# A change to a kernel

A Trainium2 kernel in raw Bass. Each change is traced through the code before it is run; then its result is given, and at the end why.

## The inputs

From the reference program:

~~~python
kernel_name = 'mk_dlrm_tower_d1_rec_r8_1dcc26'
~~~

The reference program's inputs, by name, type and shape:

~~~text
dense_ctx: float32 [512, 16]
ids: int32 [512, 32]
tbl_0: float32 [12500, 256]
tbl_1: float32 [1250, 256]
tbl_2: float32 [12500, 256]
tbl_3: float32 [1000, 256]
tbl_4: float32 [12500, 256]
tbl_5: float32 [1250, 256]
tbl_6: float32 [1250, 256]
tbl_7: float32 [1250, 256]
tbl_8: float32 [1250, 256]
tbl_9: float32 [12500, 256]
tbl_10: float32 [12500, 256]
tbl_11: float32 [1250, 256]
tbl_12: float32 [1000, 256]
tbl_13: float32 [1000, 256]
tbl_14: float32 [1250, 256]
tbl_15: float32 [1250, 256]
tbl_16: float32 [12500, 256]
tbl_17: float32 [12500, 256]
tbl_18: float32 [1250, 256]
tbl_19: float32 [1000, 256]
tbl_20: float32 [12500, 256]
tbl_21: float32 [1250, 256]
tbl_22: float32 [1250, 256]
tbl_23: float32 [1250, 256]
tbl_24: float32 [1000, 256]
tbl_25: float32 [1250, 256]
tbl_26: float32 [1250, 256]
tbl_27: float32 [1250, 256]
tbl_28: float32 [1000, 256]
tbl_29: float32 [1000, 256]
tbl_30: float32 [1000, 256]
tbl_31: float32 [1250, 256]
W_top1: float32 [512, 512]
b_top1: float32 [512]
W_top2: float32 [512, 256]
b_top2: float32 [256]
W_top3: float32 [256, 1]
~~~

## The kernel

This version passes the check below.

~~~python
from contextlib import ExitStack
import concourse.bass as bass
import numpy as np
from concourse import mybir
F32 = mybir.dt.float32
I32 = mybir.dt.int32
ALU = mybir.AluOpType
ACT = mybir.ActivationFunctionType
P = 128
B = 512
F = 32
D = 256
KD = D // P
CTX = 16
H1, H2 = 512, 256
KH1, KH2 = H1 // P, H2 // P
J = P // F
TILES = B // J
PAIRS = TILES // 2
UNIT = 8
UNITS = TILES // UNIT
RING = 8
XT_RING = 8
S = F // 2
Q = 4
MM = S // Q
N = 128
WARM = 14
FIRST = 4
BATCHES = [(0, 32), (32, 32), (64, 32), (96, 32)]
LAST = len(BATCHES) - 1
TURN = [(first + tiles) // 2 + 2 for first, tiles in BATCHES]
LAST_UNIT = UNITS - 1
LAST_PAIR = PAIRS - 1
CELLS = [(j, q) for j in range(J) for q in range(Q)]
DVE_CELLS, ACT_CELLS = CELLS[:9], CELLS[9:]
LAST_CELLS = [CELLS[:7], CELLS[7:13], CELLS[13:]]
LANE = np.arange(F)[:, None]
SLOT = np.arange(S)[None, :]
TAKES_UPPER = np.where(LANE < S, LANE >= SLOT, LANE - S < SLOT)
def ended_unit(p):
    return 2 * p // UNIT if (2 * p + 2) % UNIT == 0 else None
def samples(batch):
    first, tiles = BATCHES[batch]
    return slice(first * J, (first + tiles) * J)
def count(batch):
    return BATCHES[batch][1] * J
def dlrm_tower(nc, table, ids, eye, takes_upper, ctx_t, w1z, w1c, b1, w2, b2, w3, y):
    with ExitStack() as stack:
        def sbuf(name, shape, dt=F32):
            return stack.enter_context(nc.sbuf_tensor(name, shape, dt))
        def psum(name, shape):
            return stack.enter_context(nc.psum_tensor(name, shape, F32))
        def sem(name):
            return stack.enter_context(nc.semaphore(name))
        ids_sb = sbuf("ids_sb", [P, B // J + 1], I32)
        row_number = sbuf("row_number", [P, B // J], I32)
        rows = sbuf("rows", [P, RING, D])
        identity = sbuf("identity", [P, P])
        b1_sb = sbuf("b1_sb", [P, KH1])
        b2_sb = sbuf("b2_sb", [P, KH2])
        w3_sb = sbuf("w3_sb", [P, KH2])
        upper_sb = sbuf("upper_sb", [P, UNIT, S], I32)
        xt = sbuf("xt", [P, XT_RING, 2, KD, P])
        slots = sbuf("slots", [P, 2, UNIT, F])
        z = sbuf("z", [P, MM, B])
        ctx_sb = sbuf("ctx_sb", [CTX, B])
        w1c_sb = sbuf("w1c_sb", [CTX, H1])
        w1z_sb = sbuf("w1z_sb", [P, MM, H1])
        w2_sb = sbuf("w2_sb", [P, KH1, H2])
        h1_sb = sbuf("h1_sb", [P, KH1, N])
        h2_sb = sbuf("h2_sb", [P, KH2, N])
        y_sb = sbuf("y_sb", [1, B])
        xt_ps = [psum(f"xt_ps{i}", [P, 2, KD, P]) for i in range(2)]
        gram_ps = [psum(f"gram_ps{i}", [P, UNIT, J, F]) for i in range(2)]
        mlp_ps = [psum(f"mlp_ps{i}", [P, 4, N]) for i in range(2)]
        ids_loaded = sem("ids_loaded")
        identity_loaded = sem("identity_loaded")
        upper_loaded = sem("upper_loaded")
        ctx_loaded = sem("ctx_loaded")
        w1_loaded = sem("w1_loaded")
        b1_loaded = sem("b1_loaded")
        b2_loaded = sem("b2_loaded")
        w3_loaded = sem("w3_loaded")
        w2_loaded = sem("w2_loaded")
        numbered = sem("numbered")
        rows_landed = [sem(f"rows_landed{i}") for i in range(RING)]
        transposed = sem("pairs_transposed")
        xt_ready = [sem("xt_even_ready"), sem("xt_odd_ready")]
        last_xt_ready = [sem("xt_126_ready"), sem("xt_127_ready")]
        gram_ready = sem("gram_pairs_ready")
        blocks_ready = sem("blocks_ready")
        last_blocks_ready = sem("last_blocks_ready")
        slots_ready = sem("slots_ready")
        z_dve = sem("z_dve")
        z_act = sem("z_act")
        z_pool = sem("z_pool")
        h1_done = sem("h1_done")
        h1_ready = sem("h1_ready")
        h2_done = sem("h2_done")
        h2_ready = sem("h2_ready")
        y_done = sem("y_done")
        y_ready = sem("y_ready")
        y_stored = sem("y_stored")
        def h1_ps(batch, n):
            if batch == LAST and n < 2:
                return xt_ps[n][:, 0, 0, 0:count(batch)]
            if batch == LAST:
                return gram_ps[0][:, UNIT // 2 * (n - 2)].rearrange("p j f -> p (j f)")[:, 0:count(batch)]
            return mlp_ps[n % 2][:, n // 2, 0:count(batch)]
        def tile_ps(n):
            return xt_ps[0][:, 0] if n == TILES - 1 else xt_ps[n // 2 % 2][:, n % 2]
        def product_ps(n):
            if n >= 2 * LAST_PAIR:
                return mlp_ps[0][:, n % 2, :]
            return gram_ps[n // UNIT % 2][:, n % UNIT].rearrange("p j f -> p (j f)")
        def h2_ps(batch, n):
            return mlp_ps[n][:, 2, 0:count(batch)]
        def y_ps(batch):
            return mlp_ps[0][0:1, 3, 0:count(batch)]
        block = stack.enter_context(nc.Block())
        @block.sync
        def _(sp):
            sp.dma_start(ids_sb[:], ids).then_inc(ids_loaded, 16)
            sp.dma_start(identity[:], eye).then_inc(identity_loaded, 16)
            sp.wait_ge(transposed, 1)
            sp.dma_start(upper_sb[:], takes_upper).then_inc(upper_loaded, 16)
            sp.dma_start(ctx_sb[:], ctx_t).then_inc(ctx_loaded, 16)
            sp.dma_start(w1c_sb[:], w1c).then_inc(ctx_loaded, 16)
            sp.dma_start(w1z_sb[:], w1z).then_inc(w1_loaded, 16)
            sp.dma_start(b1_sb[:], b1).then_inc(b1_loaded, 16)
            sp.dma_start(w2_sb[:], w2.rearrange("(k p) n -> p k n", p=P)).then_inc(w2_loaded, 16)
            sp.dma_start(b2_sb[:], b2).then_inc(b2_loaded, 16)
            sp.dma_start(w3_sb[:], w3).then_inc(w3_loaded, 16)
            sp.wait_ge(y_ready, LAST + 1)
            sp.dma_start(y.rearrange("b o -> o b"), y_sb[:]).then_inc(y_stored, 16)
            sp.wait_ge(y_stored, 16)
        def spread(engine, copy, cells, done, u):
            engine.wait_ge(slots_ready, u + 1 if u < LAST_UNIT else u + 2)
            to = z[:].rearrange("p m (g j) -> p m g j", j=J)
            for j, q in cells:
                held = slots[F * j:F * j + F, u % 2, :, 0:S].rearrange("p g (m q) -> p m g q", q=Q)
                last = copy(to[F * q:F * q + F, :, UNIT * u:UNIT * (u + 1), j], held[:, :, :, q])
            last.then_inc(done, 1)
        @block.gpsimd
        def _(pool):
            for n in range(TILES):
                if n in (0, FIRST):
                    pool.wait_ge(numbered, 1 if n == 0 else 2)
                if n >= RING and n % 2 == 0:
                    pool.wait_ge(transposed, (n - RING) // 2 + 1)
                nc.gpsimd.indirect_dma_start(
                    rows[:, n % RING, :], None, table,
                    bass.IndirectOffsetOnAxis(ap=row_number[:, n:n + 1], axis=0),
                ).then_inc(rows_landed[n % RING], 16)
            spread(pool, nc.gpsimd.tensor_copy, LAST_CELLS[2], z_pool, LAST_UNIT)
        def copy_pair(engine, copy, p):
            if p >= XT_RING:
                engine.wait_ge(gram_ready, p - XT_RING + 1)
            engine.wait_ge(transposed, p + 1)
            copy(xt[:, p % XT_RING], xt_ps[p % 2][:]).then_inc(xt_ready[p % 2], 1)
        def copy_last(engine, copy, i):
            engine.wait_ge(gram_ready, LAST_PAIR - XT_RING + 1)
            engine.wait_ge(transposed, LAST_PAIR + 1 + i)
            copy(xt[:, LAST_PAIR % XT_RING, i], tile_ps(2 * LAST_PAIR + i)).then_inc(last_xt_ready[i], 1)
        def take_blocks(engine, copy, quadrants, u, tiles, pairs, done):
            engine.wait_ge(gram_ready, pairs)
            if u >= 2:
                engine.wait_ge(z_dve, u - 1)
                engine.wait_ge(z_act, u - 1)
            for j in quadrants:
                held = gram_ps[u % 2][F * j:F * j + F, tiles, j, :]
                if pairs == PAIRS:
                    held = mlp_ps[0][F * j:F * j + F, 0:2, :].rearrange("p g (j f) -> p g j f", j=J)[:, :, j, :]
                last = copy(slots[F * j:F * j + F, u % 2, tiles, :], held)
            last.then_inc(done, 1)
        ALL, FIRST_SIX, LAST_TWO = slice(0, UNIT), slice(0, UNIT - 2), slice(UNIT - 2, UNIT)
        @block.vector
        def _(dve):
            def take_upper(u, tiles, taken, times):
                dve.wait_ge(upper_loaded, 16)
                dve.wait_ge(taken, times)
                nc.vector.copy_predicated(slots[:, u % 2, tiles, 0:S], upper_sb[:, tiles, :],
                                          slots[:, u % 2, tiles, S:F]).then_inc(slots_ready, 1)
            def relu2(batch, n):
                dve.wait_ge(b2_loaded, 16)
                dve.wait_ge(h2_done, batch * KH2 + (n + 1))
                nc.vector.tensor_scalar(h2_sb[:, n, 0:count(batch)], h2_ps(batch, n), b2_sb[:, n:n + 1], 0.0,
                                        ALU.add, ALU.max).then_inc(h2_ready, 1)
            def keep_y(batch):
                dve.wait_ge(y_done, batch + 1)
                nc.vector.tensor_copy(y_sb[0:1, samples(batch)], y_ps(batch)).then_inc(y_ready, 1)
            def unit(u):
                take_blocks(dve, nc.vector.tensor_copy, (0, 1), u, ALL, UNIT // 2 * (u + 1), blocks_ready)
                take_upper(u, ALL, blocks_ready, 2 * (u + 1))
                spread(dve, nc.vector.tensor_copy, DVE_CELLS, z_dve, u)
            dve.wait_ge(ids_loaded, 16)
            for tiles in (slice(0, FIRST), slice(FIRST, TILES)):
                some = ids_sb[:, tiles]
                nc.vector.tensor_tensor(row_number[:, tiles], some, ids_sb[:, TILES:TILES + 1].broadcast_to(some.shape),
                                        ALU.add).then_inc(numbered, 1)
            for p in range(LAST_PAIR):
                if p % 2 == 0:
                    copy_pair(dve, nc.vector.tensor_copy, p)
                if p and ended_unit(p - 1) is not None:
                    unit(ended_unit(p - 1))
                for batch in range(LAST):
                    if p == TURN[batch] + KH1:
                        for n in range(KH2):
                            relu2(batch, n)
                    if p == TURN[batch] + KH1 + 1:
                        keep_y(batch)
            copy_last(dve, nc.vector.tensor_copy, 0)
            take_blocks(dve, nc.vector.tensor_copy, (0, 1), LAST_UNIT, FIRST_SIX, LAST_PAIR, blocks_ready)
            take_upper(LAST_UNIT, FIRST_SIX, blocks_ready, 2 * UNITS)
            take_blocks(dve, nc.vector.tensor_copy, (0, 1), LAST_UNIT, LAST_TWO, PAIRS, last_blocks_ready)
            take_upper(LAST_UNIT, LAST_TWO, last_blocks_ready, 2)
            spread(dve, nc.vector.tensor_copy, LAST_CELLS[0], z_dve, LAST_UNIT)
            for n in range(KH2):
                relu2(LAST, n)
            keep_y(LAST)
        @block.scalar
        def _(act):
            def relu1(batch, n):
                act.wait_ge(b1_loaded, 16)
                act.wait_ge(h1_done, batch * KH1 + (n + 1))
                nc.scalar.activation(h1_sb[:, n, 0:count(batch)], h1_ps(batch, n), ACT.Relu,
                                     bias=b1_sb[:, n:n + 1]).then_inc(h1_ready, 1)
            def unit(u):
                take_blocks(act, nc.scalar.copy, (2, 3), u, ALL, UNIT // 2 * (u + 1), blocks_ready)
                spread(act, nc.scalar.copy, ACT_CELLS, z_act, u)
            for p in range(LAST_PAIR):
                if p and ended_unit(p - 1) is not None:
                    unit(ended_unit(p - 1))
                if p % 2 == 1:
                    copy_pair(act, nc.scalar.copy, p)
                for batch in range(LAST):
                    if TURN[batch] <= p < TURN[batch] + KH1:
                        relu1(batch, p - TURN[batch])
            take_blocks(act, nc.scalar.copy, (2, 3), LAST_UNIT, FIRST_SIX, LAST_PAIR, blocks_ready)
            copy_last(act, nc.scalar.copy, 1)
            take_blocks(act, nc.scalar.copy, (2, 3), LAST_UNIT, LAST_TWO, PAIRS, last_blocks_ready)
            spread(act, nc.scalar.copy, LAST_CELLS[1], z_act, LAST_UNIT)
            for n in range(KH1):
                relu1(LAST, n)
        @block.tensor
        def _(pe):
            def transpose(n):
                pe.wait_ge(rows_landed[n % RING], 16 * (n // RING + 1))
                for k in range(KD):
                    done = nc.tensor.transpose(tile_ps(n)[:, k, :], rows[:, n % RING, k * P:(k + 1) * P], identity[:])
                return done
            def transposes(p):
                if p >= 2:
                    pe.wait_ge(xt_ready[p % 2], p // 2)
                transpose(2 * p)
                transpose(2 * p + 1).then_inc(transposed, 1)
            def last_transposes():
                pe.wait_ge(xt_ready[1], LAST_PAIR // 2)
                transpose(TILES - 2).then_inc(transposed, 1)
                pe.wait_ge(xt_ready[0], LAST_PAIR // 2 + 1)
                transpose(TILES - 1).then_inc(transposed, 1)
            def product(n):
                for k in range(KD):
                    x = xt[:, n // 2 % XT_RING, n % 2, k, :]
                    done = nc.tensor.matmul(product_ps(n), x, x, start=(k == 0), stop=(k == KD - 1))
                return done
            def gram(p):
                u = 2 * p // UNIT
                pe.wait_ge(xt_ready[p % 2], p // 2 + 1)
                if 2 * p % UNIT == 0 and u >= 2:
                    pe.wait_ge(blocks_ready, 2 * (u - 1))
                product(2 * p)
                product(2 * p + 1).then_inc(gram_ready, 1)
            def last_gram():
                pe.wait_ge(y_ready, LAST)
                pe.wait_ge(last_xt_ready[0], 1)
                product(TILES - 2)
                pe.wait_ge(last_xt_ready[1], 1)
                product(TILES - 1).then_inc(gram_ready, 1)
            def context(batch, n):
                pe.wait_ge(ctx_loaded, 32)
                if batch and n == 0:
                    pe.wait_ge(y_ready, batch)
                nc.tensor.matmul(h1_ps(batch, n), w1c_sb[:, n * P:(n + 1) * P], ctx_sb[:, samples(batch)],
                                 start=True, stop=False)
            def z_complete(batch):
                first, tiles = BATCHES[batch]
                pe.wait_ge(w1_loaded, 16)
                pe.wait_ge(z_dve, (first + tiles) // UNIT)
                pe.wait_ge(z_act, (first + tiles) // UNIT)
                if batch == LAST:
                    pe.wait_ge(z_pool, 1)
            def layer1(batch, n):
                for m in range(MM):
                    done = nc.tensor.matmul(h1_ps(batch, n), w1z_sb[:, m, n * P:(n + 1) * P], z[:, m, samples(batch)],
                                            start=False, stop=(m == MM - 1))
                done.then_inc(h1_done, 1)
            def layer2(batch, n, chunks):
                pe.wait_ge(w2_loaded, 16)
                for k in chunks:
                    pe.wait_ge(h1_ready, batch * KH1 + (k + 1))
                    last = nc.tensor.matmul(h2_ps(batch, n), w2_sb[:, k, n * P:(n + 1) * P],
                                            h1_sb[:, k, 0:count(batch)], start=(k == 0), stop=(k == KH1 - 1))
                    if k == KH1 - 1:
                        last.then_inc(h2_done, 1)
            def layer3(batch):
                pe.wait_ge(w3_loaded, 16)
                for k in range(KH2):
                    pe.wait_ge(h2_ready, batch * KH2 + (k + 1))
                    last = nc.tensor.matmul(y_ps(batch), w3_sb[:, k:k + 1], h2_sb[:, k, 0:count(batch)], start=(k == 0),
                                            stop=(k == KH2 - 1))
                last.then_inc(y_done, 1)
            pe.wait_ge(identity_loaded, 16)
            for p in range(LAST_PAIR):
                transposes(p)
                if p:
                    gram(p - 1)
                for batch in range(LAST):
                    n = p - TURN[batch]
                    if 0 <= n < KH1:
                        if n == 0:
                            z_complete(batch)
                        if n >= 2:
                            pe.wait_ge(h1_ready, batch * KH1 + (n - 1))
                        context(batch, n)
                        layer1(batch, n)
                    if n == KH1:
                        pe.wait_ge(h1_ready, batch * KH1 + KH1)
                        for i in range(KH2):
                            layer2(batch, i, range(KH1))
                    if n == KH1 + 1:
                        layer3(batch)
            gram(LAST_PAIR - 1)
            last_transposes()
            last_gram()
            pe.wait_ge(last_xt_ready[0], 1)
            pe.wait_ge(last_xt_ready[1], 1)
            pe.wait_ge(blocks_ready, 2 * LAST_UNIT)
            for n in range(KH1):
                context(LAST, n)
            for _ in range(WARM):
                nc.tensor.transpose(mlp_ps[1][:, 3, :], identity[:], identity[:])
            z_complete(LAST)
            layer1(LAST, 0)
            for k in range(KH1):
                if k + 1 < KH1:
                    layer1(LAST, k + 1)
                for n in range(KH2):
                    layer2(LAST, n, [k])
            layer3(LAST)
def kernel(**inputs):
    import concourse.bacc as bacc
    from concourse.bass_utils import run_bass_kernel_spmd
    tables = [np.asarray(inputs[f"tbl_{f}"]) for f in range(F)]
    first_row = np.concatenate([[0], np.cumsum([t.shape[0] for t in tables])[:-1]]).astype(np.int32)
    w1 = np.asarray(inputs["W_top1"])
    pair_row = np.zeros((F, F), np.int64)
    pair_row[np.triu_indices(F, k=1)] = np.arange(F * (F - 1) // 2)
    w1z = np.zeros((P, MM, H1), w1.dtype)
    for lane in range(F):
        for slot in range(S):
            other = slot + S * int(TAKES_UPPER[lane, slot])
            if lane != other and not (lane >= S and other == lane - S):
                w1z[F * (slot % Q) + lane, slot // Q] = w1[pair_row[min(lane, other), max(lane, other)]]
    arrays = {
        "table": np.concatenate(tables),
        "ids": np.concatenate([np.asarray(inputs["ids"]).reshape(B // J, P).T, np.tile(first_row, J)[:, None]], axis=1),
        "eye": np.eye(P, dtype=np.float32),
        "takes_upper": np.repeat(np.tile(TAKES_UPPER.astype(np.int32), (J, 1))[:, None, :], UNIT, axis=1),
        "ctx_t": np.ascontiguousarray(np.asarray(inputs["dense_ctx"]).T),
        "w1z": w1z,
        "w1c": np.ascontiguousarray(w1[F * (F - 1) // 2:]),
        "b1": np.ascontiguousarray(np.asarray(inputs["b_top1"]).reshape(KH1, P).T),
        "w2": np.asarray(inputs["W_top2"]),
        "b2": np.ascontiguousarray(np.asarray(inputs["b_top2"]).reshape(KH2, P).T),
        "w3": np.ascontiguousarray(np.asarray(inputs["W_top3"]).reshape(KH2, P).T),
    }
    nc = bacc.Bacc("TRN2", target_bir_lowering=False, num_devices=1)
    drams = [nc.dram_tensor(f"in_{name}", a.shape, mybir.dt.from_np(a.dtype), kind="ExternalInput").ap()
             for name, a in arrays.items()]
    y = nc.dram_tensor("out_y", (B, 1), F32, kind="ExternalOutput").ap()
    dlrm_tower(nc, *drams, y)
    result = run_bass_kernel_spmd(nc, [{f"in_{name}": a for name, a in arrays.items()}], core_ids=[0])
    return result.results[0]["out_y"]
~~~

## The check

Each version is built for the chip and then run in the instruction-level simulator with its race detector on. The run must end, and the outputs must be finite and agree with the reference within bounds. A version can fail by a data race, a semaphore race, a deadlock, NaN or inf, wrong values, a read of memory that it has not written, or a refusal by the build. The simulator fills memory that was never written with NaN and refuses most reads of bytes that still belong to an earlier tile.

## Change 1, to the kernel above

~~~diff
--- before.py
+++ after.py
@@ -33,7 +33,6 @@
 LAST_UNIT = UNITS - 1
 LAST_PAIR = PAIRS - 1
 CELLS = [(j, q) for j in range(J) for q in range(Q)]
-DVE_CELLS, ACT_CELLS = CELLS[:9], CELLS[9:]
 LAST_CELLS = [CELLS[:7], CELLS[7:13], CELLS[13:]]
 LANE = np.arange(F)[:, None]
 SLOT = np.arange(S)[None, :]
@@ -86,11 +85,12 @@
         numbered = sem("numbered")
         rows_landed = [sem(f"rows_landed{i}") for i in range(RING)]
         transposed = sem("pairs_transposed")
-        xt_ready = [sem("xt_even_ready"), sem("xt_odd_ready")]
+        xt_ready = sem("xt_pairs_ready")
         last_xt_ready = [sem("xt_126_ready"), sem("xt_127_ready")]
         gram_ready = sem("gram_pairs_ready")
         blocks_ready = sem("blocks_ready")
-        last_blocks_ready = sem("last_blocks_ready")
+        first_six_ready = sem("first_six_ready")
+        last_two_ready = sem("last_two_ready")
         slots_ready = sem("slots_ready")
         z_dve = sem("z_dve")
         z_act = sem("z_act")
@@ -158,16 +158,13 @@
             if p >= XT_RING:
                 engine.wait_ge(gram_ready, p - XT_RING + 1)
             engine.wait_ge(transposed, p + 1)
-            copy(xt[:, p % XT_RING], xt_ps[p % 2][:]).then_inc(xt_ready[p % 2], 1)
+            copy(xt[:, p % XT_RING], xt_ps[p % 2][:]).then_inc(xt_ready, 1)
         def copy_last(engine, copy, i):
             engine.wait_ge(gram_ready, LAST_PAIR - XT_RING + 1)
             engine.wait_ge(transposed, LAST_PAIR + 1 + i)
             copy(xt[:, LAST_PAIR % XT_RING, i], tile_ps(2 * LAST_PAIR + i)).then_inc(last_xt_ready[i], 1)
         def take_blocks(engine, copy, quadrants, u, tiles, pairs, done):
             engine.wait_ge(gram_ready, pairs)
-            if u >= 2:
-                engine.wait_ge(z_dve, u - 1)
-                engine.wait_ge(z_act, u - 1)
             for j in quadrants:
                 held = gram_ps[u % 2][F * j:F * j + F, tiles, j, :]
                 if pairs == PAIRS:
@@ -191,17 +188,15 @@
                 dve.wait_ge(y_done, batch + 1)
                 nc.vector.tensor_copy(y_sb[0:1, samples(batch)], y_ps(batch)).then_inc(y_ready, 1)
             def unit(u):
-                take_blocks(dve, nc.vector.tensor_copy, (0, 1), u, ALL, UNIT // 2 * (u + 1), blocks_ready)
-                take_upper(u, ALL, blocks_ready, 2 * (u + 1))
-                spread(dve, nc.vector.tensor_copy, DVE_CELLS, z_dve, u)
+                take_blocks(dve, nc.vector.tensor_copy, range(J), u, ALL, UNIT // 2 * (u + 1), blocks_ready)
+                take_upper(u, ALL, blocks_ready, u + 1)
+                spread(dve, nc.vector.tensor_copy, CELLS, z_dve, u)
             dve.wait_ge(ids_loaded, 16)
             for tiles in (slice(0, FIRST), slice(FIRST, TILES)):
                 some = ids_sb[:, tiles]
                 nc.vector.tensor_tensor(row_number[:, tiles], some, ids_sb[:, TILES:TILES + 1].broadcast_to(some.shape),
                                         ALU.add).then_inc(numbered, 1)
             for p in range(LAST_PAIR):
-                if p % 2 == 0:
-                    copy_pair(dve, nc.vector.tensor_copy, p)
                 if p and ended_unit(p - 1) is not None:
                     unit(ended_unit(p - 1))
                 for batch in range(LAST):
@@ -211,10 +206,10 @@
                     if p == TURN[batch] + KH1 + 1:
                         keep_y(batch)
             copy_last(dve, nc.vector.tensor_copy, 0)
-            take_blocks(dve, nc.vector.tensor_copy, (0, 1), LAST_UNIT, FIRST_SIX, LAST_PAIR, blocks_ready)
-            take_upper(LAST_UNIT, FIRST_SIX, blocks_ready, 2 * UNITS)
-            take_blocks(dve, nc.vector.tensor_copy, (0, 1), LAST_UNIT, LAST_TWO, PAIRS, last_blocks_ready)
-            take_upper(LAST_UNIT, LAST_TWO, last_blocks_ready, 2)
+            take_blocks(dve, nc.vector.tensor_copy, (0, 1), LAST_UNIT, FIRST_SIX, LAST_PAIR, first_six_ready)
+            take_upper(LAST_UNIT, FIRST_SIX, first_six_ready, 2)
+            take_blocks(dve, nc.vector.tensor_copy, (0, 1), LAST_UNIT, LAST_TWO, PAIRS, last_two_ready)
+            take_upper(LAST_UNIT, LAST_TWO, last_two_ready, 2)
             spread(dve, nc.vector.tensor_copy, LAST_CELLS[0], z_dve, LAST_UNIT)
             for n in range(KH2):
                 relu2(LAST, n)
@@ -226,20 +221,15 @@
                 act.wait_ge(h1_done, batch * KH1 + (n + 1))
                 nc.scalar.activation(h1_sb[:, n, 0:count(batch)], h1_ps(batch, n), ACT.Relu,
                                      bias=b1_sb[:, n:n + 1]).then_inc(h1_ready, 1)
-            def unit(u):
-                take_blocks(act, nc.scalar.copy, (2, 3), u, ALL, UNIT // 2 * (u + 1), blocks_ready)
-                spread(act, nc.scalar.copy, ACT_CELLS, z_act, u)
             for p in range(LAST_PAIR):
-                if p and ended_unit(p - 1) is not None:
-                    unit(ended_unit(p - 1))
-                if p % 2 == 1:
-                    copy_pair(act, nc.scalar.copy, p)
+                copy_pair(act, nc.scalar.copy, p)
                 for batch in range(LAST):
                     if TURN[batch] <= p < TURN[batch] + KH1:
                         relu1(batch, p - TURN[batch])
-            take_blocks(act, nc.scalar.copy, (2, 3), LAST_UNIT, FIRST_SIX, LAST_PAIR, blocks_ready)
+            act.wait_ge(z_dve, LAST_UNIT - 1)
+            take_blocks(act, nc.scalar.copy, (2, 3), LAST_UNIT, FIRST_SIX, LAST_PAIR, first_six_ready)
             copy_last(act, nc.scalar.copy, 1)
-            take_blocks(act, nc.scalar.copy, (2, 3), LAST_UNIT, LAST_TWO, PAIRS, last_blocks_ready)
+            take_blocks(act, nc.scalar.copy, (2, 3), LAST_UNIT, LAST_TWO, PAIRS, last_two_ready)
             spread(act, nc.scalar.copy, LAST_CELLS[1], z_act, LAST_UNIT)
             for n in range(KH1):
                 relu1(LAST, n)
@@ -252,13 +242,12 @@
                 return done
             def transposes(p):
                 if p >= 2:
-                    pe.wait_ge(xt_ready[p % 2], p // 2)
+                    pe.wait_ge(xt_ready, p - 1)
                 transpose(2 * p)
                 transpose(2 * p + 1).then_inc(transposed, 1)
             def last_transposes():
-                pe.wait_ge(xt_ready[1], LAST_PAIR // 2)
+                pe.wait_ge(xt_ready, LAST_PAIR)
                 transpose(TILES - 2).then_inc(transposed, 1)
-                pe.wait_ge(xt_ready[0], LAST_PAIR // 2 + 1)
                 transpose(TILES - 1).then_inc(transposed, 1)
             def product(n):
                 for k in range(KD):
@@ -267,9 +256,9 @@
                 return done
             def gram(p):
                 u = 2 * p // UNIT
-                pe.wait_ge(xt_ready[p % 2], p // 2 + 1)
+                pe.wait_ge(xt_ready, p + 1)
                 if 2 * p % UNIT == 0 and u >= 2:
-                    pe.wait_ge(blocks_ready, 2 * (u - 1))
+                    pe.wait_ge(blocks_ready, u - 1)
                 product(2 * p)
                 product(2 * p + 1).then_inc(gram_ready, 1)
             def last_gram():
@@ -288,8 +277,8 @@
                 first, tiles = BATCHES[batch]
                 pe.wait_ge(w1_loaded, 16)
                 pe.wait_ge(z_dve, (first + tiles) // UNIT)
-                pe.wait_ge(z_act, (first + tiles) // UNIT)
                 if batch == LAST:
+                    pe.wait_ge(z_act, 1)
                     pe.wait_ge(z_pool, 1)
             def layer1(batch, n):
                 for m in range(MM):
@@ -336,7 +325,7 @@
             last_gram()
             pe.wait_ge(last_xt_ready[0], 1)
             pe.wait_ge(last_xt_ready[1], 1)
-            pe.wait_ge(blocks_ready, 2 * LAST_UNIT)
+            pe.wait_ge(blocks_ready, LAST_UNIT)
             for n in range(KH1):
                 context(LAST, n)
             for _ in range(WARM):
~~~

### Trace

1. Hunks in diff order.
- Constants: `DVE_CELLS` and `ACT_CELLS` are deleted.
- Semaphores: the `xt_ready` list becomes one semaphore. `last_blocks_ready` is replaced by `first_six_ready` and `last_two_ready`.
- `copy_pair` increments the single `xt_ready`. `take_blocks` loses its `z_dve`/`z_act` waits, which touches the reuse of `slots`.
- DVE `unit`: all four quadrants, `take_upper` at `blocks_ready` u+1, spread over all of `CELLS`. DVE loop: no `copy_pair`.
- DVE tail: the new semaphores, each at 2.
- ACT: `unit` is gone, every pair is copied, and `act.wait_ge(z_dve, LAST_UNIT - 1)` is added.
- PE: the `xt_ready` thresholds, `blocks_ready` thresholds and `z_act` wait are renumbered.

2. Names. Constants: TILES=128, PAIRS=64, UNITS=16, LAST_UNIT=15, LAST_PAIR=63. Uses of `xt_ready` remain in `copy_pair`, `transposes`, `last_transposes` and `gram`, none indexed. No printed line still uses `last_blocks_ready`, `DVE_CELLS` or `ACT_CELLS`. The names resolve.

3. `xt_ready`. ACT alone increments it, for p=0..62, so value v means pairs 0..v-1 are copied. `transposes(2)` waits for 1 (pair 0, same `xt_ps[0]`); `transposes(30)` waits for 29 (pair 28); `transposes(62)` waits for 61 (pair 60). `gram(p)` waits for p+1. Each value names exactly the pair needed. `last_transposes` waits for 63: pair 61 has left `xt_ps[1]` and pair 62 has left `xt_ps[0]`, so dropping the second wait before tile 127 exposes nothing. Tiles 126 and 127 use different banks.

4. `xt` ring reuse. Pair p on ACT waits `gram_ready` p-7, so `gram(p-8)` is finished; for p=62 that is 55. DVE's `copy_last` 0 writes slot 7 after `gram_ready` 56, when pair 55 has been consumed. The write order across ACT and DVE runs through PE.

5. Does removing the two waits let unit u overwrite `slots[:, u % 2]` too early? Readers of units 0..14 are now DVE's own `take_upper` and `spread`, since ACT has no unit work there and Pool spreads only unit 15. Take u=2: the unit 0 spread precedes unit 1, whose `take_upper` waits `blocks_ready` 2 and whose spread waits `slots_ready` 2. Both increments come from DVE instructions behind the unit 0 spread. The Trainium skill describes the VectorE queue as strict FIFO, and those waits have seen a later instruction complete. Unit 8 has unit 7 in between and unit 15 has unit 14, so the order holds on DVE.

6. ACT still writes quadrants 2 and 3 of `slots[:, 1]` in unit 15. The previous user is unit 13, read by DVE. `act.wait_ge(z_dve, LAST_UNIT - 1)` asks for 14, which is the completed spread of unit 13. The later LAST_TWO write sits behind the same wait. This overwrite is ordered.

7. Reads after writes on DVE inside a unit. `take_upper` waits `blocks_ready` u+1, the increment of this unit's fourth copy; the total over units 0..14 is 15. `spread` waits `slots_ready` u+1. In the tail the two `take_upper` calls bring `slots_ready` to 16 and 17, and all three unit 15 spreads wait for 17.

8. Can different increments satisfy a tail wait wrongly? `first_six_ready` receives one from DVE and one from ACT, waited at 2; `last_two_ready` the same. Both are needed, and the semaphores are separate. `blocks_ready` and `z_dve` have one incrementing engine each.

9. `gram_ps` reuse. `gram(8)` starts u=2 and waits `blocks_ready` 1 (unit 0 emptied from `gram_ps[0]`); `gram(28)`, u=7, waits 6 (unit 5); `gram(60)`, u=15, waits 14 (unit 13). Before the last contexts PE waits for 15, covering unit 14 in `gram_ps[0]`. In units 0..14 only DVE reads these banks. In the tail DVE takes quadrants 0 and 1 while ACT takes 2 and 3; the skill's PSUM page says different quadrants of one bank do not collide. The last two tiles are read from `mlp_ps[0]` while PE goes on in `xt_ps`, `gram_ps[0]` and `mlp_ps[1]`.

10. `z` completeness. `CELLS` holds 16 (j, q) pairs, so DVE fills all of units 0..14. Batch 0 waits `z_dve` 4 (units 0..3), batch 2 waits 12. The last waits `z_dve` 16, `z_act` 1 and `z_pool` 1; ACT and Pool each increment once, and the three LAST_CELLS parts (7, 6, 3) make 16. Nothing in `z` stays unwritten.

11. New DVE operands: a copy from PSUM quadrants 2 and 3 into the same `slots` partitions, and SBUF copies from partition 64 to quadrants 1, 2 and 3 and from partition 96 to quadrant q. Each is one-input fp32 with starts in multiples of 32. No two-input quadrant hazard arises: `copy_predicated` starts everything at partition 0.

12. Deadlock at p=18..24. PE at 18 waits `z_dve` 4; DVE's unit 3 at p=16 needs `gram_ready` 16, already issued. PE at 20 needs `h1_ready` 1, which ACT supplies after `copy_pair(18)`. ACT at 21 needs `transposed` 22 and `h1_done` 4, both from PE up to 21. PE at 22 then gets `h1_ready` 4; DVE's unit 4 needs `gram_ready` 20 and precedes `relu2`. `keep_y` at 23 precedes unit 5, whose `gram_ready` 24 follows at PE 24. `gram(24)` needs `blocks_ready` 5, from unit 4. The chain advances.

13. Tail. ACT copies pair 62, which frees PE's wait for 63. ACT's first-six waits (`z_dve` 14, `gram_ready` 63) do not need its own `copy_last`. DVE's `copy_last` 0 needs `transposed` 64, then its `take_upper` needs ACT's half, which ACT gives before blocking on `transposed` 65. `last_gram` needs `y_ready` 3, set by DVE at p=55. No cycle.

14. Removed `copy_pair` and ACT-unit waits: does `relu1` lean on them? It waits `h1_done` itself, and PE's in-order matmuls put the previous batch's `h1_sb` reads before that increment. `relu2` likewise waits `h2_done`.

15. Weighing. The riskiest new access is ACT's write into `slots[:, 1]` for unit 15, closed by `act.wait_ge(z_dve, LAST_UNIT - 1)`; next is DVE's own reuse of `slots`, closed by the intervening unit's `blocks_ready` and `slots_ready` waits. No fault was found, so a pass is expected.

Verdict before the run: it passes the check (chance of passing: 92 in 100).

### Result

The version passed the check. It also gave the right result on a Trainium2 chip.

## Why change 1 passed

A near version failed with a semaphore race:

~~~text
SemaphoreRace: Activation (I-1175) increments semaphore 123:blocks_ready from 15 to 16 and is not ordered after DVE (I-904)'s wait for it >= 15, which can be met by DVE (I-901) (incremented it to 15) and also by this update: on hardware the wait may pass after either.
~~~

From that version to this one:

~~~diff
--- before.py
+++ after.py
@@ -90,5 +90,6 @@
         gram_ready = sem("gram_pairs_ready")
         blocks_ready = sem("blocks_ready")
-        last_blocks_ready = sem("last_blocks_ready")
+        first_six_ready = sem("first_six_ready")
+        last_two_ready = sem("last_two_ready")
         slots_ready = sem("slots_ready")
         z_dve = sem("z_dve")
@@ -206,8 +207,8 @@
                         keep_y(batch)
             copy_last(dve, nc.vector.tensor_copy, 0)
-            take_blocks(dve, nc.vector.tensor_copy, (0, 1), LAST_UNIT, FIRST_SIX, LAST_PAIR, blocks_ready)
-            take_upper(LAST_UNIT, FIRST_SIX, blocks_ready, LAST_UNIT + 2)
-            take_blocks(dve, nc.vector.tensor_copy, (0, 1), LAST_UNIT, LAST_TWO, PAIRS, last_blocks_ready)
-            take_upper(LAST_UNIT, LAST_TWO, last_blocks_ready, 2)
+            take_blocks(dve, nc.vector.tensor_copy, (0, 1), LAST_UNIT, FIRST_SIX, LAST_PAIR, first_six_ready)
+            take_upper(LAST_UNIT, FIRST_SIX, first_six_ready, 2)
+            take_blocks(dve, nc.vector.tensor_copy, (0, 1), LAST_UNIT, LAST_TWO, PAIRS, last_two_ready)
+            take_upper(LAST_UNIT, LAST_TWO, last_two_ready, 2)
             spread(dve, nc.vector.tensor_copy, LAST_CELLS[0], z_dve, LAST_UNIT)
             for n in range(KH2):
@@ -227,7 +228,7 @@
                         relu1(batch, p - TURN[batch])
             act.wait_ge(z_dve, LAST_UNIT - 1)
-            take_blocks(act, nc.scalar.copy, (2, 3), LAST_UNIT, FIRST_SIX, LAST_PAIR, blocks_ready)
+            take_blocks(act, nc.scalar.copy, (2, 3), LAST_UNIT, FIRST_SIX, LAST_PAIR, first_six_ready)
             copy_last(act, nc.scalar.copy, 1)
-            take_blocks(act, nc.scalar.copy, (2, 3), LAST_UNIT, LAST_TWO, PAIRS, last_blocks_ready)
+            take_blocks(act, nc.scalar.copy, (2, 3), LAST_UNIT, LAST_TWO, PAIRS, last_two_ready)
             spread(act, nc.scalar.copy, LAST_CELLS[1], z_act, LAST_UNIT)
             for n in range(KH1):
~~~

Most fragile is `blocks_ready`. After the change it counts units, and DVE's `take_upper(u, ALL, blocks_ready, u + 1)` waits for 15 in unit 14. ACT, meanwhile, runs its tail after only `act.wait_ge(z_dve, LAST_UNIT - 1)`, which is unit 13's spread, and `gram_ready` 63. Nothing orders ACT's first-six `take_blocks` after DVE's unit 14 wait, or after the increments that wait counts.

In the near version that ACT call incremented `blocks_ready`. The message says so: Activation I-1175 takes it from 15 to 16, unordered after DVE I-904's wait for at least 15, which DVE I-901 meets. I-904 is likely unit 14's `take_upper` wait. If ACT came first, its increment could stand in for DVE's own copies.

The differing lines give the first six tiles `first_six_ready`, raised once by DVE and once by ACT and waited at 2. Now only DVE increments `blocks_ready`, 15 times, so each threshold names one DVE unit. PE's `pe.wait_ge(blocks_ready, LAST_UNIT)` likewise counts DVE's units alone, though PE was already behind unit 14 there through `last_xt_ready[0]`.

The rule behind the message: an increment that could stand in for one a wait is meant to count must be ordered after that wait, or after the increments the wait counts. In the kernel before the change, unit 14's threshold was 30, and ACT's tail increment was ordered after that wait: it waited for `gram_ready` 63, which needed pair 62, and DVE copied pair 62 after unit 14. The change moved that copy to ACT and so removed the order.

The trace in hindsight. The forecast was right. Step 8 decided it: "`blocks_ready` and `z_dve` have one incrementing engine each", with both tail semaphores needing both increments. The result settles the open orderings in steps 5 and 6 on the reuse of `slots`, and in steps 12 and 13 on progress, for the simulator; the separate chip run gave the right result. Step 15 ranked the `slots` write as the riskiest access; the near version's run shows the sharing of `blocks_ready` was a real place to break.

To carry over. When a change makes one engine the sole counter of a semaphore, check that no other engine's tail still increments it without being ordered after the earlier waits or after the increments they count; if one does, a threshold no longer names one producer.
